# A change to a kernel

A Trainium2 kernel in Tile for eight cores. Each change is traced through the code before it is run; then its result is given, and at the end why.

## The inputs

From the reference program:

~~~python
kernel_name = 'mk_perceiver_d1_seqx_r2_eb7e4a'
~~~

The reference program's inputs, by name, type and shape, before any split over the cores:

~~~text
x: bfloat16 [8, 64, 512]
ctx_1024: bfloat16 [8, 1601, 512]
L0_xattn_Wq: bfloat16 [512, 512]
L0_xattn_bq: bfloat16 [512]
L0_xattn_Wkv: bfloat16 [512, 1024]
L0_xattn_bkv: bfloat16 [1024]
L0_xattn_Wproj: bfloat16 [512, 512]
L0_xattn_bproj: bfloat16 [512]
L0_attn_WQ: bfloat16 [16, 512, 64]
L0_attn_WK: bfloat16 [16, 512, 64]
L0_attn_WV_down: bfloat16 [16, 512, 64]
L0_attn_WV_up: bfloat16 [16, 64, 512]
L0_ffn_Wg: bfloat16 [512, 8]
L0_ffn_bg: bfloat16 [8]
L0_ffn_W1: bfloat16 [8, 512, 2048]
L0_ffn_b1: bfloat16 [8, 2048]
L0_ffn_W2: bfloat16 [8, 2048, 512]
L0_ffn_b2: bfloat16 [8, 512]
~~~

## The kernel

This version passes the check below. Parts that the changes do not touch are left out, as marked.

~~~python
from concourse import mybir
import concourse.bass as bass
BF = mybir.dt.bfloat16
F32 = mybir.dt.float32
I32 = mybir.dt.int32
ALU = mybir.AluOpType
ACT = mybir.ActivationFunctionType
AX = mybir.AxisListType
GROUPS = [list(range(8))]
RANKS = ("core_a", "core_b", "hbm")
FMIN = -3.4028234663852886e38
LN_EXP_SET = 6
CAP = 256
# ... lines 14 to 23 left out
def kernel(tc, ins, outs):
    nc = tc.nc
    V, S, G, T, SP = nc.vector, nc.scalar, nc.gpsimd, nc.tensor, nc.sync
    KG = [(1536, 1, 65), (0, 4, 128), (512, 4, 128), (1024, 4, 128)]
    with (
        tc.tile_pool(name="one", bufs=1) as one,
        tc.tile_pool(name="work", bufs=2) as work,
        tc.tile_pool(name="ps_a", bufs=2, space=bass.MemoryType.PSUM) as psa,
        tc.tile_pool(name="ps_b", bufs=2, space=bass.MemoryType.PSUM) as psb,
        tc.tile_pool(name="ps_c", bufs=2, space=bass.MemoryType.PSUM) as psc,
        tc.tile_pool(name="ps_d", bufs=1, space=bass.MemoryType.PSUM) as psd,
    ):
        def sb(name, shape, dt=BF, tag=None):
            return one.tile(shape, dt, name=name, tag=tag or name)
        def wk_(name, shape, dt=BF):
            return work.tile(shape, dt, name=name, bufs=2 if name == "cT" else 1)
        def pa(shape, dt=F32):
            return psa.tile(shape, dt, name="pa")
        def pb(shape, dt=F32):
            return psb.tile(shape, dt, name="pb")
        def pc(shape, dt=F32):
            return psc.tile(shape, dt, name="pc")
        def row(ap):
# ... lines 47 to 55 stand in the diff
        def load_ctx(g):
            r0, nt, kw = KG[g]
            SP.dma_start(out=ctx_sb[g][:], in_=ctx[r0:r0 + nt * kw, :].rearrange("(p t) d -> p t d", t=nt))
        wk = sb("wk", [128, 4, 512])
        wv = sb("wv", [128, 4, 512])
        wq = sb("wq", [128, 4, 512])
        bq = sb("bq", [1, 512])
# ... lines 63 to 65 left out
        SP.dma_start(out=x_sb[:], in_=ins["x"][0])
        load_ctx(1)
        for h in range(2):
            SP.dma_start(out=wk[:, :, 256 * h:256 * h + 256], in_=Wkv[:, :, 256 * h:256 * h + 256])
        SP.dma_start(out=wq[:], in_=ins["L0_xattn_Wq"].rearrange("(k p) c -> p k c", p=128))
        SP.dma_start(out=bq[:], in_=row(ins["L0_xattn_bq"]))
        SP.dma_start(out=wv[:], in_=Wkv[:, :, 512:1024])
# ... lines 73 to 82 stand in the diff
                SP.dma_start(out=t[:, k], in_=ins[key].rearrange("n (k p) d -> k p n d", k=4)[k])
            return t
        wU = sb("wU", [128, 8, 512])
        SP.dma_start(out=wU[:], in_=ins["L0_attn_WV_up"].rearrange("(q h) d e -> (h d) q e", h=2))
        wK = headw("wK", "L0_attn_WK")
        wQ = headw("wQ", "L0_attn_WQ")
        wD = headw("wD", "L0_attn_WV_down")
        wg = sb("wg", [128, 4, 8])
        SP.dma_start(out=wg[:], in_=ins["L0_ffn_Wg"].rearrange("(k p) e -> p k e", k=4))
        bg = sb("bg", [64, 8])
        SP.dma_start(out=bg[:], in_=row(ins["L0_ffn_bg"]).to_broadcast([64, 8]))
        w1 = sb("w1", [128, 4, 2048])
        SP.dma_start(out=w1[:], in_=ins["L0_ffn_W1"][0].rearrange("(k p) h -> p k h", k=4))
        b1 = sb("b1", [128, 16])
        SP.dma_start(out=b1[:], in_=ins["L0_ffn_b1"][0].rearrange("(p k) -> p k", k=16))
        b2 = sb("b2", [1, 512])
        SP.dma_start(out=b2[:], in_=ins["L0_ffn_b2"][:, :])
        w2 = sb("w2", [128, 16, 512])
        SP.dma_start(out=w2[:], in_=ins["L0_ffn_W2"][0].rearrange("(p k) c -> p k c", k=16))
        wz = sb("wz", [128, 128])
        V.memset(wz[:], 0.0)
# ... lines 104 to 110 stand in the diff
        eps = sb("eps", [128, 1], F32)
        G.memset(eps[:], 1e-5)
        va = []
        for g, (_, nt, kw) in enumerate(KG):
            t = sb(f"va{g}", [kw, nt, 16, 33])
            G.memset(t[:, :, :, 32:33], 1.0)
# ... lines 117 to 123 left out
        def rsqrt(out, src, bias=0.0):
            n = src.shape[0]
            S.activation(out, src, ACT.Ln, bias=eps[0:n])
            S.activation(out, out, ACT.Exp, scale=-0.5, bias=bias)
# ... lines 128 to 131 left out
        V.tensor_scalar(out=xn1[:], in0=x_sb[:], scalar1=mv1[:, 0:1], scalar2=r1[:], op0=ALU.subtract, op1=ALU.mult)
        xn1T = sb("xn1T", [128, 4, 64])
        def q_proj():
            xps = pa([128, 4, 64], BF)
            for k in range(4):
                T.transpose(xps[:, k, :], xn1[:, k * 128:(k + 1) * 128], ident[0:64, 0:64])
            V.tensor_copy(xn1T[:], xps[:])
            qps = pb([128, 4, 64])
            for m in range(4):
                for k in range(4):
# ... lines 142 to 172 stand in the diff
            cT = wk_("cT", [128, 4, 4, 128])
            for t in range(nt):
                ps = pa([128, 4, 128], BF)
                for k in range(4):
                    T.transpose(ps[:, k, 0:kw], c[:, t, k * 128:(k + 1) * 128], ident[0:kw, 0:kw])
                V.tensor_copy(cT[:, :, t, 0:kw], ps[:, :, 0:kw])
            n = nt * kw
            for m in range(4):
                ps = pb([128, 512])
# ... lines 182 to 187 left out
            for t in range(nt):
                ps = pb([128, 512])
                for k in range(4):
                    T.matmul(ps[0:kw, :], cT[:, k, t, 0:kw], wv[:, k, :], start=(k == 0), stop=(k == 3))
                V.tensor_copy(va[g][:, t, :, 0:32], ps[0:kw].rearrange("p (h d) -> p h d", d=32))
                pending.append((g, t, scores(g, t)))
                if len(pending) > 1:
                    pg, ptt, ppt = pending.pop(0)
# ... lines 196 to 201 stand in the diff
        G.tensor_copy(identf[:], ident[:])
        mean1 = sb("mean1", [128, 128])
        G.memset(mean1[:], 1.0 / 512)
        blk = sb("blk", [128, 128])
        G.memset(blk[:], 0.0)
        G.memset(blk[0:64, 0:64], 1.0)
# ... lines 208 to 211 left out
        maskT = sb("maskT", [128, 8, 64])
        G.memset(eye[:], 0.0)
        G.memset(maskT[:], 0.0)
        for h in range(2):
            hs = slice(64 * h, 64 * h + 64)
            G.affine_select(out=eye[hs], in_=eye[hs], compare_op=ALU.not_equal, fill=1.0, base=0, pattern=[[1, 64]], channel_multiplier=-1)
            G.affine_select(out=maskT[hs], in_=maskT[hs], compare_op=ALU.is_ge, fill=-1e30, base=0, pattern=[[0, 8], [-1, 64]], channel_multiplier=1)
        qk = sb("qk", [128, 8, 128])
# ... lines 220 to 222 left out
        iotaC = sb("iotaC", [128, CAP])
        G.iota(iotaC[:], pattern=[[1, CAP]], base=1, channel_multiplier=0, allow_small_or_imprecise_dtypes=True)
        upto = sb("upto", [128, 128])
        G.memset(upto[:], 1.0)
        G.affine_select(out=upto[:], in_=upto[:], compare_op=ALU.is_ge, fill=0.0, base=0, pattern=[[1, 128]], channel_multiplier=-1)
        onesb = sb("onesb", [128, 128])
        G.memset(onesb[:], 1.0)
        pid = nc.gpsimd.partition_id()
        own = sb("own", [64, 4, 128])
# ... lines 232 to 239 stand in the diff
            rm = sb(tag + "_rm", [128, n], F32)
            rmb = sb(tag + "_rmb", [128, n])
            for k in range(n):
                jk = wk_("cjunk", [128, 512])
                S.activation(jk[:], w[:, k, :], ACT.Identity, accum_out=rm[:, k:k + 1])
            V.tensor_scalar(out=rm[:], in0=rm[:], scalar1=1.0 / 512, scalar2=None, op0=ALU.mult)
# ... lines 246 to 252 left out
        wpc, wpm = centre(wp, 4, "wp")
        wUc, wUm = centre(wU, 8, "wU", 1.0 / 16)
        xb = sb("xb", [64, 512], F32)
        G.tensor_tensor(out=xb[:], in0=x_sb[:], in1=bpj[:], op=ALU.add)
        mvb = ln_stats(xb[:], 64, "xb")
        V.tensor_scalar(out=xb[:], in0=xb[:], scalar1=mvb[:, 0:1], scalar2=None, op0=ALU.subtract)
# ... lines 259 to 266 left out
            T.transpose(xrp[:, m, :], xb[:, m * 128:(m + 1) * 128], identf[0:64, 0:64])
        xrT = sb("xrT", [128, 4, 64], F32)
        V.tensor_tensor(out=xrT[:], in0=xrp[:], in1=bws[:].unsqueeze(2).to_broadcast([128, 4, 64]), op=ALU.add)
        B4 = [128, 4, 64]
        B8 = [128, 8, 64]
        rec = sb("rec", [128, 8], F32)
# ... lines 273 to 386 stand in the diff
        V.tensor_tensor(out=rrb[:], in0=rr[:], in1=dge[:], op=ALU.mult)
        nps = pc(B8)
        for i in range(4):
# ... lines 390 to 396 stand in the diff
        bad = sb("bad", [128, 3, 8], F32)
        V.tensor_scalar(out=bad[:, 0], in0=d2[:].rearrange("p a b -> p (a b)"), scalar1=DEN_LO, scalar2=None, op0=ALU.is_ge)
        V.scalar_tensor_tensor(out=bad[:, 0], in0=d2[:].rearrange("p a b -> p (a b)"), scalar=DEN_HI, in1=bad[:, 0], op0=ALU.is_le, op1=ALU.mult)
        V.tensor_scalar(out=bad[:, 1], in0=rec[:], scalar1=1.0 / DEN_HI, scalar2=None, op0=ALU.is_ge)
        V.scalar_tensor_tensor(out=bad[:, 1], in0=rec[:], scalar=1.0 / DEN_LO, in1=bad[:, 1], op0=ALU.is_le, op1=ALU.mult)
        V.tensor_scalar(out=bad[:, 2], in0=bad[:, 0], scalar1=zc[:], scalar2=None, op0=ALU.is_gt)
        V.tensor_tensor(out=bad[:, 1], in0=bad[:, 1], in1=bad[:, 2], op=ALU.min)
        okm = sb("okm", [128, 1], F32)
# ... lines 405 to 416 stand in the diff
            mg = wk_("mg", [128, 8, 4], F32)
# ... lines 418 to 458 stand in the diff
            V.tensor_reduce(out=mz[:], in_=tri[:], axis=AX.X, op=ALU.max)
            V.tensor_tensor(out=tri[:], in0=tri[:], in1=mz[:].unsqueeze(2).to_broadcast(B8), op=ALU.subtract)
            S.activation(tri[:], tri[:], ACT.Exp, scale=0.125)
# ... lines 462 to 620 stand in the diff
~~~

## The check

Each version is built for the chip and then run in the instruction-level simulator with its race detector on. The run must end, and the outputs must be finite and agree with the reference within bounds. A version can fail by a data race, a semaphore race, a deadlock, NaN or inf, wrong values, a read of memory that it has not written, or a refusal by the build. The simulator fills memory that was never written with NaN and refuses most reads of bytes that still belong to an earlier tile. Tile gives a tile its slot at its first write; tiles of one tag take their slots in the order in which the code first writes them, while other ready work may be reordered; a deadlock over slots is found when the kernel is built. The race detector takes semaphore waits and drains, with what follows from them, as order. Queue order serves between TensorE's matmuls and transposes, except in the row-tile case below; on another engine it does not order a compute instruction's write after an earlier compute instruction's read, whatever the distance. It also counts as data races, when nothing orders them, two engines on one PSUM bank and 32-partition quadrant, reads included; two matmuls from different row tiles of one tiling mode into one bank and quadrant; and two Pool instructions in which different Q7 cores both read or both write the same 16 partitions, the cores being counted from each operand's start partition. A wait on an engine's compute instruction covers its earlier compute instructions. Most reads of SBUF or PSUM bytes last written under another tensor's name are refused, padding included.

## Change 1, to the kernel above

~~~diff
--- before.py
+++ after.py
@@ -47,9 +47,9 @@
             return ap.rearrange("(o c) -> o c", o=1)
         S.add_instruction(mybir.InstLoadActFuncSet(name=nc.get_next_instruction_name(), act_func_set_id=LN_EXP_SET, engine=mybir.EngineType.Activation, ins=[], outs=[]))
         av = psd.tile([128, 2, 512], F32, name="av")
-        def keep_busy(n, w=128):
+        def keep_busy(n, rhs):
             for _ in range(n):
-                T.matmul(av[:, 0, 0:w], wz[:], wz[:, 0:w], start=True, stop=True, skip_group_check=True)
+                T.matmul(av[0:rhs.shape[0], 0, 0:rhs.shape[1]], wz[0:rhs.shape[0], 0:rhs.shape[0]], rhs, start=True, stop=True, skip_group_check=True)
         ctx = ins["ctx_1024"][0]
         Wkv = ins["L0_xattn_Wkv"].rearrange("(k p) c -> p k c", p=128)
         ctx_sb = [sb(f"ctx{g}", [kw, nt, 512]) for g, (_, nt, kw) in enumerate(KG)]
@@ -73,10 +73,14 @@
         load_ctx(2)
         load_ctx(3)
         wp = sb("wp", [128, 4, 512])
-        SP.dma_start(out=wp[:], in_=ins["L0_xattn_Wproj"].rearrange("(k p) c -> p k c", p=128))
+        wpr = ins["L0_xattn_Wproj"].rearrange("(q i d) c -> q d i c", q=4, i=4)
+        for q in range(4):
+            SP.dma_start(out=wp[32 * q:32 * q + 32], in_=wpr[q])
         SP.dma_start(out=bpj[:], in_=row(ins["L0_xattn_bproj"]).to_broadcast([64, 512]))
         bvT = sb("bvT", [128, 4])
-        SP.dma_start(out=bvT[:], in_=ins["L0_xattn_bkv"][512:1024].rearrange("(k p) -> p k", p=128))
+        bvr = ins["L0_xattn_bkv"][512:1024].rearrange("(q i d) -> q d i", q=4, i=4)
+        for q in range(4):
+            SP.dma_start(out=bvT[32 * q:32 * q + 32], in_=bvr[q])
         def headw(name, key):
             t = one.tile([128, 4, 16, 64], BF, name=name, tag=name)
             for k in range(4):
@@ -104,7 +108,7 @@
         ident = sb("ident", [128, 128])
         G.memset(ident[:], 0.0)
         G.affine_select(out=ident[:], in_=ident[:], compare_op=ALU.not_equal, fill=1.0, base=0, pattern=[[-1, 128]], channel_multiplier=1)
-        qb = sb("qb", [128, 4, 256])
+        qb = sb("qb", [128, 4, 128])
         V.memset(qb[:], 0.0)
         ones1 = sb("ones1", [1, 128])
         G.memset(ones1[:], 1.0)
@@ -142,31 +146,31 @@
                     T.matmul(qps[:, m, :], wq[:, k, m * 128:(m + 1) * 128], xn1T[:, k, :], start=(m == 0 and k == 0), stop=False, skip_group_check=True)
                 T.matmul(qps[:, m, :], bq[:, m * 128:(m + 1) * 128], ones1[:, 0:64], start=False, stop=True, skip_group_check=True)
             for j in range(4):
-                V.tensor_copy(qb[32 * j:32 * j + 32, :, 64 * j:64 * j + 64], qps[32 * j:32 * j + 32])
+                V.tensor_copy(qb[32 * j:32 * j + 32, :, 64 * (j % 2):64 * (j % 2) + 64], qps[32 * j:32 * j + 32])
         scale = 32 ** -0.5
         kT = [sb(f"kT{g}", [128, 4, nt * kw]) for g, (_, nt, kw) in enumerate(KG)]
         def scores(g, t, negmax=None):
             _, nt, kw = KG[g]
-            pt = work.tile([128, 8, 2, 64], BF, name="pt", bufs=3)
-            for hf in range(2):
-                ps = pc([128, 512])
-                for i in range(2):
-                    m = hf * 2 + i
-                    T.matmul(ps[0:kw, i * 256:(i + 1) * 256], kT[g][:, m, t * kw:(t + 1) * kw], qb[:, m, :],
-                             start=(i == 0), stop=True, skip_group_check=True)
+            pt = work.tile([128, 4, 2, 128], BF, name="pt", bufs=3)
+            ps = [pc([128, 4, 128]) for _ in range(2)]
+            for m in range(4):
+                for a in range(2):
+                    rows = slice(64 * a, 64 * a + 64)
+                    T.matmul(ps[a][0:kw, m, :], kT[g][rows, m, t * kw:(t + 1) * kw], qb[rows, m, :], start=(m == 0), stop=True, skip_group_check=True)
+            for a in range(2):
                 if negmax is not None:
                     sel, mT = negmax
-                    for i in range(4):
-                        T.matmul(ps[0:kw, i * 128:(i + 1) * 128], sel[:, hf * 4 + i, 0:kw], mT[:], start=False, stop=True, skip_group_check=True)
-                S.activation(pt[0:kw, :, hf, :], ps[0:kw].rearrange("p (q n) -> p q n", n=64), ACT.Exp, scale=scale)
+                    for m in range(4):
+                        T.matmul(ps[a][0:kw, m, :], sel[:, 2 * m + a, 0:kw], mT[:], start=False, stop=True, skip_group_check=True)
+                S.activation(pt[0:kw, :, a, :], ps[a][0:kw], ACT.Exp, scale=scale)
             return pt
         def attend(g, t, pt, first, last):
             kw = KG[g][2]
-            for pr in range(8):
-                b, q = pr // 4, pr % 4
-                T.matmul(av[:, b, q * 66:q * 66 + 66], pt[0:kw, pr].rearrange("p h n -> p (h n)"), va[g][0:kw, t, pr::8, :],
+            for p in range(8):
+                b, q = p % 2, p // 2
+                T.matmul(av[:, b, q * 66:q * 66 + 66], pt[0:kw, p // 2, p % 2, :], va[g][0:kw, t, 2 * p:2 * p + 2, :],
                          start=(first and q == 0), stop=last, skip_group_check=True)
-        keep_busy(24)
+        keep_busy(24, wz[:])
         pending = []
         for g, (_, nt, kw) in enumerate(KG):
             c = ctx_sb[g]
@@ -196,6 +200,8 @@
                     attend(pg, ptt, ppt, pg == 0, False)
         pg, ptt, ppt = pending.pop(0)
         attend(pg, ptt, ppt, False, True)
+        tiny = sb("tiny", [1, 128])
+        G.memset(tiny[:], 1e-37)
         ln8 = sb("ln8", [128, 1], F32)
         G.memset(ln8[:], -2.0794415416798357)
         identf = sb("identf", [128, 128], F32)
@@ -232,8 +238,6 @@
         G.memset(own[:], 0.0)
         ido = ident[0:64, 0:64].rearrange("p (t q) -> p t q", t=4)
         G.tensor_copy(own[:, :, bass.ds(pid * 16, 16)], ido)
-        yov = sb("yov", [128, 4, 512])
-        G.memset(yov[:], 0.0)
         pidf = sb("pidf", [128, 1], F32)
         G.tensor_copy(pidf[:], iota8[:, bass.ds(pid, 1)])
         def centre(w, n, tag, by=1.0):
@@ -273,114 +277,125 @@
         aoT = sb("aoT", [128, 2, 128])
         x1T = sb("x1T", B4, F32)
         x2T = sb("x2T", B4, F32)
-        pay = sb("pay", [64, 264], F32)
         x2c = sb("x2c", [64, 512], F32)
+        pay = sb("pay", [64, 265], F32)
         vd = sb("vd", B8)
+        x1b = sb("x1b", B4)
+        x2b = sb("x2b", B4)
         def bc(ap, n):
             return ap.unsqueeze(1).to_broadcast([ap.shape[0], n, ap.shape[1]])
         def cross_out():
             ao = wk_("ao", [128, 8, 32])
             avv = av[:, :, 0:264].rearrange("p b (q c) -> p b q c", q=4)
+            recv = rec[:].rearrange("p (b q) -> p b q", b=2)
+            V.reciprocal(recv, avv[:, :, :, 32])
             for h in range(2):
                 hs = slice(64 * h, 64 * h + 64)
-                V.reciprocal(rec[hs].rearrange("p (b q) -> p b q", b=2), avv[hs, :, :, 33 * h + 32])
                 V.tensor_tensor(out=ao[hs].rearrange("p (b q) d -> p b q d", b=2), in0=avv[hs, :, :, 33 * h:33 * h + 32],
-                                in1=rec[hs].rearrange("p (b q) -> p b q", b=2).unsqueeze(3).to_broadcast([64, 2, 4, 32]), op=ALU.mult)
-            aops = pa([128, 2, 128], BF)
+                                in1=recv[hs].unsqueeze(3).to_broadcast([64, 2, 4, 32]), op=ALU.mult)
             for b in range(2):
-                T.transpose(aops[:, b, :], ao[:, 4 * b:4 * b + 4, :].rearrange("p q d -> p (q d)"), ident[:])
-            V.tensor_copy(aoT[:, 0], aops[:, 0])
-            S.copy(aoT[:, 1], aops[:, 1])
+                aops = pa([128, 128], BF)
+                T.transpose(aops[:], ao[:, 4 * b:4 * b + 4, :].rearrange("p q d -> p (q d)"), ident[:])
+                V.tensor_scalar(out=aoT[:, b, :], in0=aops[:], scalar1=1e8, scalar2=None, op0=ALU.min)
             prj = pb(B4)
-            for i, (b, h) in enumerate([(0, 0), (0, 1), (1, 0), (1, 1)]):
+            for i in range(4):
                 for m in range(4):
-                    T.matmul(prj[:, m, :], wpc[:, 2 * h + b, m * 128:(m + 1) * 128], aoT[:, b, 64 * h:64 * h + 64],
+                    T.matmul(prj[:, m, :], wpc[:, i, m * 128:(m + 1) * 128], aoT[:, i // 2, 64 * (i % 2):64 * (i % 2) + 64],
                              start=(i == 0 and m == 0), stop=(i == 3), skip_group_check=True)
-            x1b = wk_("x1b", B4)
             V.tensor_tensor(out=x1b[:], in0=prj[:], in1=xrT[:], op=ALU.add)
             V.tensor_tensor(out=x1T[:], in0=prj[:], in1=xrT[:], op=ALU.add)
-            return x1b
-        def rstd_cols(xbf, tag):
-            sq = wk_(tag + "sq", B4)
-            S.activation(sq[:], xbf, ACT.Square)
-            vps = pa([128, 64])
+        def mean_square(sq, out, cols):
             for k in range(4):
-                T.matmul(vps[:], mean1[:], sq[:, k, :], start=(k == 0), stop=(k == 3))
-            r = wk_(tag + "r", [128, 64], F32)
-            rsqrt(r[:], vps[:])
-            return r, sq
-        def headproj(w, x1b, pool):
-            ps = pool(B8)
-            for pr in range(8):
+                T.matmul(out, sq[:, k, :], cols, start=(k == 0), stop=(k == 3)) if cols.shape[1] == 1 else \
+                    T.matmul(out, cols, sq[:, k, :], start=(k == 0), stop=(k == 3))
+        def headproj(w, ps, p0, p1, first=True):
+            for pr in range(p0, p1):
                 for k in range(4):
-                    T.matmul(ps[:, pr, :], w[:, k, 2 * pr:2 * pr + 2, :].rearrange("p n d -> p (n d)"), x1b[:, k, :],
-                             start=(pr == 0 and k == 0), stop=(k == 3), skip_group_check=True)
-            return ps
-        def finish(x1b, r2, dn):
-            dl = pb(B4)
-            for pr in range(8):
-                for m in range(4):
-                    T.matmul(dl[:, m, :], wUc[:, pr, m * 128:(m + 1) * 128], vd[:, pr, :], start=(pr == 0 and m == 0), stop=(pr == 7), skip_group_check=True)
-            x2b = wk_("x2b", B4)
-            V.tensor_tensor(out=x2b[:], in0=dl[:], in1=dn[:], op=ALU.add)
-            V.tensor_tensor(out=x2T[:], in0=dl[:], in1=dn[:], op=ALU.add)
-            sq = wk_("csq", B4)
-            S.activation(sq[:], x2b[:], ACT.Square)
-            vr = pa([64, 4])
-            for k in range(4):
-                T.matmul(vr[:, 0:1], sq[:, k, :], mean1[:, 0:1], start=(k == 0), stop=(k == 3))
-            r3 = wk_("r3", [64, 1], F32)
-            rsqrt(r3[:], vr[:, 0:1])
-            xp = pb([64, 4, 128])
-            for m in range(4):
-                T.transpose(xp[:, m, :], x2T[:, m, :], identf[:])
-            V.tensor_scalar(out=pay[:, 0:256].bitcast(BF), in0=xp[:].rearrange("p a b -> p (a b)"), scalar1=r3[:], scalar2=None, op0=ALU.mult)
-            lps = pa([64, 8])
-            for k in range(4):
-                T.matmul(lps[:], x2b[:, k, :], wg[:, k, :], start=(k == 0), stop=(k == 3))
-            V.scalar_tensor_tensor(out=pay[:, 256:264], in0=lps[:], scalar=r3[:], in1=bg[:], op0=ALU.mult, op1=ALU.add)
-            S.copy(x2c[:], xp[:].rearrange("p a b -> p (a b)"))
+                    T.matmul(ps[:, pr - p0, :], w[:, k, 2 * pr:2 * pr + 2, :].rearrange("p n d -> p (n d)"), x1b[:, k, :],
+                             start=(first and pr == p0 and k == 0), stop=(k == 3), skip_group_check=True)
         def resid(r2):
             rp = wk_("rp", [128, 64], F32)
             G.tensor_scalar(out=rp[:], in0=r2[:], scalar1=1.0, scalar2=None, op0=ALU.add)
             dn = wk_("dn", B4, F32)
             G.tensor_tensor(out=dn[:], in0=x1T[:], in1=bc(rp[:], 4), op=ALU.mult)
             return dn
-        x1b = cross_out()
+        def finish(dn, busy=None):
+            dl = pc(B4)
+            for pr in range(8):
+                for m in range(4):
+                    T.matmul(dl[:, m, :], wUc[:, pr, m * 128:(m + 1) * 128], vd[:, pr, :], start=(pr == 0 and m == 0), stop=(pr == 7), skip_group_check=True)
+            V.tensor_tensor(out=x2b[:], in0=dl[:], in1=dn[:], op=ALU.add)
+            V.tensor_tensor(out=x2T[:], in0=dl[:], in1=dn[:], op=ALU.add)
+            sq = wk_("csq", B4)
+            S.activation(sq[:], x2b[:], ACT.Square)
+            lps = pa([64, 8])
+            for k in range(4):
+                T.matmul(lps[:], x2b[:, k, :], wg[:, k, :], start=(k == 0), stop=(k == 3))
+            vr = pa([64, 4])
+            mean_square(sq, vr[:, 0:1], mean1[:, 0:1])
+            r3 = wk_("r3", [64, 1], F32)
+            rsqrt(r3[:], vr[:, 0:1])
+            xp = [pb([64, 2, 128]) for _ in range(2)]
+            for m in range(4):
+                T.transpose(xp[m // 2][:, m % 2, :], x2T[:, m, :], identf[:])
+            payb = pay[:, 0:256].bitcast(BF)
+            S.activation(payb[:, 256:512], xp[1][:].rearrange("p a b -> p (a b)"), ACT.Copy, scale=r3[:])
+            V.tensor_scalar(out=payb[:, 0:256], in0=xp[0][:].rearrange("p a b -> p (a b)"), scalar1=r3[:], scalar2=None, op0=ALU.mult)
+            V.scalar_tensor_tensor(out=pay[:, 256:264], in0=lps[:], scalar=r3[:], in1=bg[:], op0=ALU.mult, op1=ALU.add)
+            for i in range(2):
+                (V.tensor_copy, S.copy)[i](x2c[:, 256 * i:256 * i + 256], xp[i][:].rearrange("p a b -> p (a b)"))
+        keep_busy(10, wz[:])
+        cross_out()
+        qps = [pb([128, 4, 64]) for _ in range(2)]
+        kps = pc(B8)
         sT = pc(B8)
-        T.matmul(sT[:].rearrange("p a b -> p (a b)"), ident[:], maskT[:].rearrange("p a b -> p (a b)"), start=True, stop=True, skip_group_check=True)
-        kps = headproj(wK, x1b, pb)
-        r2, sq2 = rstd_cols(x1b[:], "b")
+        sTf = sT[:].rearrange("p a b -> p (a b)")
+        dps = av[:, 1, :].rearrange("p (a b) -> p a b", b=64)
+        kS = sb("kS", B8)
+        kq = sb("kq", B8, F32)
+        dT = sb("dT", B8)
+        ex = sb("ex", B8)
+        exf = ex[:].rearrange("p a b -> p (a b)")
+        rq = sb("rq", [128, 1], F32)
+        r2 = wk_("br", [128, 64], F32)
+        H = [slice(0, 4), slice(4, 8)]
+        T.matmul(sTf, ident[:], maskT[:].rearrange("p a b -> p (a b)"), start=True, stop=True, skip_group_check=True)
+        sq2 = wk_("bsq", B4)
+        S.activation(sq2[:], x1b[:], ACT.Square)
+        headproj(wQ, qps[0], 0, 4)
+        vps = pa([128, 64])
+        mean_square(sq2, vps[:], mean1[:])
         vr = pa([128, 4])
         for h in range(2):
-            for k in range(4):
-                T.matmul(vr[64 * h:64 * h + 64, 0:1], sq2[:, k, :], mean1[:, 0:1], start=(k == 0), stop=(k == 3))
-        rq = sb("rq", [128, 1], F32)
+            mean_square(sq2, vr[64 * h:64 * h + 64, 0:1], mean1[:, 0:1])
+        headproj(wQ, qps[1], 4, 8)
+        rsqrt(r2[:], vps[:])
         rsqrt(rq[:], vr[:, 0:1], ln8[:])
-        kS = sb("kS", B8)
-        V.tensor_tensor(out=kS[:], in0=kps[:], in1=bc(r2[:], 8), op=ALU.mult)
-        qps = headproj(wQ, x1b, pb)
-        V.tensor_copy(qk[0:64, :, 0:64], qps[0:64])
-        S.copy(qk[64:128, :, 64:128], qps[64:128])
-        kq = sb("kq", B8, F32)
-        V.tensor_tensor(out=kq[:], in0=qps[:], in1=kS[:], op=ALU.mult)
-        dps = headproj(wD, x1b, pb)
-        dT = sb("dT", B8)
-        V.tensor_tensor(out=dT[:], in0=dps[:], in1=bc(r2[:], 8), op=ALU.mult)
-        for pr in range(8):
-            T.matmul(sT[:, pr, :], qk[:, pr, :], kS[:, pr, :], start=False, stop=True, skip_group_check=True)
+        headproj(wK, kps, 0, 8)
+        headproj(wD, dps, 0, 8)
+        for i, cp in ((0, V.tensor_copy), (1, S.copy)):
+            for h in range(2):
+                hs = slice(64 * h, 64 * h + 64)
+                cp(qk[hs, H[i], 64 * h:64 * h + 64], qps[i][hs])
+        d2 = pa([128, 4, 2])
+        T.matmul(d2[:].rearrange("p a b -> p (a b)"), tiny[:], ones1[:, 0:8], start=True, stop=True, skip_group_check=True)
+        for i in range(2):
+            V.tensor_tensor(out=kS[:, H[i], :], in0=kps[:, H[i], :], in1=bc(r2[:], 4), op=ALU.mult)
+            for pr in range(4 * i, 4 * i + 4):
+                T.matmul(sT[:, pr, :], qk[:, pr, :], kS[:, pr, :], start=False, stop=True, skip_group_check=True)
+            S.activation(ex[:, H[i], :], sT[:, H[i], :], ACT.Exp, scale=rq[:])
+        for i in range(2):
+            V.tensor_tensor(out=kq[:, H[i], :], in0=qps[i][:], in1=kS[:, H[i], :], op=ALU.mult)
         dg = pa([128, 4, 2])
         for i in range(4):
             T.matmul(dg[:, i, :], kq[:, 2 * i:2 * i + 2, :].rearrange("p a b -> p (a b)"), blkf[:], start=(i == 0), stop=True, skip_group_check=True)
         dge = sb("dge", [128, 8], F32)
         S.activation(dge[:], dg[:].rearrange("p a b -> p (a b)"), ACT.Exp, scale=rq[:])
+        V.tensor_scalar(out=dge[:], in0=dge[:], scalar1=1e37, scalar2=None, op0=ALU.min)
+        V.tensor_tensor(out=dT[:], in0=dps, in1=bc(r2[:], 8), op=ALU.mult)
         dn = resid(r2)
-        ex = sb("ex", B8)
-        S.activation(ex[:], sT[:], ACT.Exp, scale=rq[:])
-        exf = ex[:].rearrange("p a b -> p (a b)")
-        d2 = pa([128, 4, 2])
         for i in range(4):
-            T.matmul(d2[:, i, :], exf[:, i * 128:(i + 1) * 128], blk[:, 63:65], start=(i == 0), stop=True, skip_group_check=True)
+            T.matmul(d2[:, i, :], exf[:, i * 128:(i + 1) * 128], blk[:, 63:65], start=False, stop=True, skip_group_check=True)
         rr = sb("rr", [128, 8], F32)
         V.reciprocal(rr[:], d2[:].rearrange("p a b -> p (a b)"))
         rrb = sb("rrb", [128, 8])
@@ -390,7 +405,8 @@
             for h in range(2):
                 T.matmul(nps[64 * h:64 * h + 64].rearrange("p a b -> p (a b)")[:, i * 128:(i + 1) * 128], rrb[:, 2 * i + h:2 * i + h + 1].to_broadcast([128, 64]), ident[:],
                          start=(i == 0), stop=True, skip_group_check=True)
-        V.tensor_tensor(out=vd[:], in0=nps[:], in1=dT[:], op=ALU.mult)
+            if i % 2:
+                V.tensor_tensor(out=vd[:, H[i // 2], :], in0=nps[:, H[i // 2], :], in1=dT[:, H[i // 2], :], op=ALU.mult)
         junk = sb("junk", B8)
         zc = sb("zc", [128, 1], F32)
         V.tensor_scalar(out=junk[:], in0=sT[:], scalar1=0.0, scalar2=0.0, op0=ALU.is_equal, op1=ALU.add, accum_out=zc[:])
@@ -405,12 +421,156 @@
         V.tensor_reduce(out=okm[:], in_=bad[:, 1], axis=AX.X, op=ALU.min)
         okb = sb("okb", [128, 1])
         V.tensor_copy(okb[:], okm[:])
-        fps = pa([1, 1])
-        T.matmul(fps[:], okb[:], blk[:, 0:1], start=True, stop=False)
-        T.matmul(fps[:], okb[:], blk[:, 64:65], start=False, stop=True)
+        finish(dn)
+        fps = pa([64, 1])
+        T.matmul(fps[:], onesb[:, 0:64], okb[:], start=True, stop=True)
+        V.tensor_copy(pay[:, 264:265], fps[:])
+        ev = sb("ev", [128, 4, 265], F32)
+        evb = ev[:, :, 0:256].bitcast(BF)
+        lgv = ev[:, :, 256:264]
+        m8 = sb("m8", [128, 4, 8], F32)
+        i8 = sb("i8", [128, 4, 8], mybir.dt.uint32)
+        s1 = sb("s1", [128, 4], F32)
+        sel = sb("sel", [128, 4])
+        p1 = sb("p1", [128, 4], F32)
+        gate = sb("gate", [128, 4], F32)
+        P = sb("P", [128, 4, CAP])
+        Pg = sb("Pg", [128, 4, CAP])
+        xg = sb("xg", [128, 4, CAP])
+        hT = [sb(f"hT{i}", [128, 8, CAP], tag=f"ctx{i + 1}") for i in range(2)]
+        x2n = sb("x2n", [64, 512])
+        dl9 = sb("dl9", [128, 4, 9], F32)
+        gj = sb("gj", [1, 1], F32)
+        zz4 = sb("zz4", [128, 4], F32)
+        gd = sb("gd", [128, 4], F32)
+        def exchange():
+            with tc.collective(replica_groups=GROUPS, shared_outs=[ev[:]], sems=1) as cc:
+                inc = cc.remote_dma_broadcast_einops(ev[:], pay[:], remote_sem=cc.sems[0], repeat="R (t p) f -> S (R p) t f", sizes={"t": 4, "p": 16})
+                cc.wait_inc(cc.sems[0], inc, acquire=[ev[:]])
+        def route():
+            for t in range(4):
+                V.max(out=m8[:, t, :], in_=lgv[:, t, :])
+            for t in range(4):
+                V.max_index(out=i8[:, t, :], in_max=m8[:, t, :], in_values=lgv[:, t, :])
+            V.tensor_scalar(out=s1[:], in0=i8[:, :, 0], scalar1=pidf[:], scalar2=None, op0=ALU.is_equal)
+            V.scalar_tensor_tensor(out=sel[:], in0=i8[:, :, 1], scalar=pidf[:], in1=s1[:], op0=ALU.is_equal, op1=ALU.add)
+            pos = pa([128, 4])
+            T.matmul(pos[:], upto[:], sel[:], start=True, stop=False, skip_group_check=True)
+            for t in range(1, 4):
+                T.matmul(pos[:, t:4], onesb[:], sel[:, 0:4 - t], start=False, stop=(t == 3), skip_group_check=True)
+            V.tensor_tensor(out=p1[:], in0=pos[:], in1=sel[:], op=ALU.mult)
+        def gates():
+            V.tensor_tensor(out=dl9[:, :, 0:8], in0=lgv, in1=m8[:, :, 0:1].to_broadcast([128, 4, 8]), op=ALU.subtract)
+            V.tensor_tensor(out=dl9[:, :, 8:9], in0=m8[:, :, 1:2], in1=m8[:, :, 0:1], op=ALU.subtract)
+            S.activation(dl9[:], dl9[:], ACT.Exp)
+            S.activation(gj[:], dl9[0:1, 0, 0:1], ACT.Gelu)
+            V.tensor_reduce(out=zz4[:], in_=dl9[:, :, 0:8], axis=AX.X, op=ALU.add)
+            e2 = dl9[:, :, 8]
+            V.tensor_scalar(out=gd[:], in0=e2, scalar1=1.0, scalar2=None, op0=ALU.add)
+            V.scalar_tensor_tensor(out=gd[:], in0=zz4[:], scalar=1e-12, in1=gd[:], op0=ALU.mult, op1=ALU.max)
+            V.reciprocal(gd[:], gd[:])
+            V.tensor_tensor(out=gate[:], in0=sel[:], in1=s1[:], op=ALU.subtract)
+            V.tensor_tensor(out=gate[:], in0=gate[:], in1=e2, op=ALU.mult)
+            V.tensor_tensor(out=gate[:], in0=gate[:], in1=s1[:], op=ALU.add)
+            V.tensor_tensor(out=gate[:], in0=gate[:], in1=gd[:], op=ALU.mult)
+        def gather(p):
+            for t in range(4):
+                V.tensor_scalar(out=P[:, t, :], in0=iotaC[:], scalar1=p[:, t:t + 1], scalar2=None, op0=ALU.is_equal)
+            xps = [pb([128, 2, CAP]) for _ in range(2)]
+            for t in range(4):
+                for k in range(4):
+                    T.matmul(xps[k // 2][:, k % 2, :], evb[:, t, k * 128:(k + 1) * 128], P[:, t, :],
+                             start=(t == 0 and k % 2 == 0), stop=(t == 3), skip_group_check=True)
+            V.tensor_copy(xg[:, 0:2, :], xps[0][:])
+            S.copy(xg[:, 2:4, :], xps[1][:])
+        def transposed(p, PT):
+            for t in range(4):
+                V.tensor_scalar(out=Pg[:, t, :], in0=iotaC[:], scalar1=p[:, t:t + 1], scalar2=gate[:, t:t + 1], op0=ALU.is_equal, op1=ALU.mult)
+            for c in range(2):
+                ps = pa([128, 4, 128], BF)
+                for t in range(4):
+                    T.transpose(ps[:, t, :], Pg[:, t, c * 128:(c + 1) * 128], ident[:])
+                V.tensor_copy(PT[:, c, :, :], ps[:])
+        def ffn1():
+            for m in range(16):
+                ps = (pb, pc)[m % 2]([128, CAP])
+                for k in range(4):
+                    T.matmul(ps[:], w1[:, k, m::16], xg[:, k, :], start=(k == 0), stop=(k == 3))
+                S.activation(hT[m // 8][:, m % 8, :], ps[:], ACT.Gelu, bias=b1[:, m:m + 1])
+        DH = [(0, 256), (256, 256)]
+        def ffn2(y, dh):
+            c0, n = DH[dh]
+            for c in range(2):
+                ps = pc([128, n])
+                for m in range(16):
+                    T.matmul(ps[:], hT[m // 8][:, m % 8, c * 128:(c + 1) * 128], w2[:, m, c0:c0 + n], start=(m == 0), stop=False)
+                T.matmul(ps[:], ones1[:], b2[:, c0:c0 + n], start=False, stop=True)
+                (V.tensor_copy if c else S.copy)(y[:, c, :], ps[:])
+        def residual():
+            mups = pa([64, 4])
+            for i in range(4):
+                T.matmul(mups[:, 0:1], aoT[:, i // 2, 64 * (i % 2):64 * (i % 2) + 64], wpm[:, i:i + 1], start=(i == 0), stop=False)
+            for k in range(4):
+                T.matmul(mups[:, 0:1], bvT[:, k:k + 1].to_broadcast([128, 64]), wpm[:, k:k + 1], start=False, stop=False)
+            for pr in range(8):
+                T.matmul(mups[:, 0:1], vd[:, pr, :], wUm[:, pr:pr + 1], start=False, stop=(pr == 7))
+            mu = wk_("mu", [64, 1], F32)
+            V.tensor_tensor(out=mu[:], in0=mups[:, 0:1], in1=mvb[:, 0:1], op=ALU.add)
+            V.tensor_scalar(out=x2n[:], in0=x2c[:], scalar1=mu[:], scalar2=None, op0=ALU.add)
+        def moe(name, PTs, ys):
+            n_pass = len(PTs)
+            for i in range(n_pass):
+                p = p1
+                if i:
+                    p = wk_("p2", [128, 4], F32)
+                    V.tensor_scalar(out=p[:], in0=p1[:], scalar1=float(-CAP * i), scalar2=None, op0=ALU.add)
+                gather(p)
+                ffn1()
+                transposed(p, PTs[i])
+                if n_pass > 1:
+                    for dh in range(2):
+                        ffn2(ys[i][dh], dh)
+            residual()
+            for dh, (c0, n) in enumerate(DH):
+                if n_pass == 1:
+                    ffn2(ys[0][dh], dh)
+                yy = one.tile([128, 4, n], BF, name=f"yy{dh}{name}", tag=f"yy{dh}")
+                z = one.tile([64, n], BF, name=f"z{dh}{name}", tag=f"z{dh}")
+                fin = one.tile([64, 8, n], BF, name=f"fin{dh}{name}", tag=("ctx3", "wv")[dh])
+                ps = [(pb, pc)[t % 2]([128, n]) for t in range(4)]
+                for i in range(n_pass):
+                    for c in range(2):
+                        for t in range(4):
+                            T.matmul(ps[t][:], PTs[i][:, c, t, :], ys[i][dh][:, c, :], start=(i == 0 and c == 0), stop=False)
+                for t in range(4):
+                    T.matmul(ps[t][:], own[:, t, :], x2n[:, c0:c0 + n], start=False, stop=True)
+                    (V.tensor_copy if t % 2 else S.copy)(yy[:, t, :], ps[t][:])
+                with tc.collective(replica_groups=GROUPS, shared_outs=[z[:]], shared_ins=[yy[:]], sems=1, stream=dh) as cc:
+                    inc = cc.remote_dma_broadcast_einops(z[:], yy[:], remote_sem=cc.sems[0], reduce="R (S p) t n -> S (t p) n", op=ALU.add)
+                    cc.wait_inc(cc.sems[0], inc, acquire=[z[:]], acquire_for_writing=[yy[:]])
+                with tc.collective(replica_groups=GROUPS, shared_outs=[fin[:]], sems=1, stream=dh) as cc:
+                    inc = cc.remote_dma_broadcast_einops(fin[:], z[:], remote_sem=cc.sems[0], repeat="R p f -> S p R f")
+                    cc.wait_inc(cc.sems[0], inc, acquire=[fin[:]])
+                SP.dma_start(out=outs[0][:, :, c0:c0 + n].rearrange("b p f -> p b f"), in_=fin[:])
+        PT1 = sb("PT1", [128, 2, 4, 128])
+        y1 = [sb(f"y1{dh}", [128, 2, n]) for dh, (_, n) in enumerate(DH)]
+        exchange()
+        route()
+        gates()
+        chk = sb("chk", [128, 36])
+        V.tensor_tensor(out=chk[:, 0:32].rearrange("p (t e) -> p t e", t=4), in0=lgv, in1=m8[:, :, 1:2].to_broadcast([128, 4, 8]), op=ALU.is_ge)
+        V.tensor_scalar(out=chk[:, 32:36], in0=ev[:, :, 264], scalar1=127.5, scalar2=10.0, op0=ALU.is_lt, op1=ALU.mult)
+        moe("a", [PT1], [y1])
+        cps = pa([1, 36])
+        T.matmul(cps[:], onesb[:, 0:1], chk[:], start=True, stop=True)
+        cn = sb("cn", [1, 9], F32)
+        V.tensor_reduce(out=cn[:, 0:8], in_=cps[:, 0:32].rearrange("p (t e) -> p e t", t=4), axis=AX.X, op=ALU.add)
+        V.tensor_reduce(out=cn[:, 8:9], in_=cps[:, 32:36], axis=AX.X, op=ALU.add)
+        V.tensor_scalar(out=cn[:, 8:9], in0=cn[:, 8:9], scalar1=float(CAP), scalar2=None, op0=ALU.mult)
+        cm = sb("cm", [1, 1], F32)
+        V.tensor_reduce(out=cm[:], in_=cn[:], axis=AX.X, op=ALU.max)
         flag = sb("flag", [1, 1], I32)
-        V.tensor_scalar(out=flag[:], in0=fps[:], scalar1=127.5, scalar2=None, op0=ALU.is_lt)
-        finish(x1b, r2, dn)
+        V.tensor_scalar(out=flag[:], in0=cm[:], scalar1=CAP + 0.5, scalar2=None, op0=ALU.is_gt)
         fv = nc.values_load(flag[0:1, 0:1], min_val=0, max_val=1)
         with tc.If(fv != 0):
             mx = wk_("mx", [128, 8], F32)
@@ -418,41 +578,47 @@
             for g, (_, nt, kw) in enumerate(KG):
                 for p in range(8):
                     ps = pb([128, 512])
-                    m, i = p // 2, p % 2
-                    T.matmul(ps[:, 0:nt * kw], qb[:, m, i * 128:(i + 1) * 128], kT[g][:, m, :], start=True, stop=True)
+                    rows = slice(64 * (p % 2), 64 * (p % 2) + 64)
+                    T.matmul(ps[:, 0:nt * kw], qb[rows, p // 2, :], kT[g][rows, p // 2, :], start=True, stop=True)
                     V.tensor_reduce(out=mg[:, p, g:g + 1], in_=ps[:, 0:nt * kw], axis=AX.X, op=ALU.max)
             V.tensor_reduce(out=mx[:], in_=mg[:], axis=AX.X, op=ALU.max)
             mps = pa([8, 128])
             T.transpose(mps[:], mx[:], identf[:])
             mT = wk_("mT", [8, 128])
             V.tensor_scalar(out=mT[:], in0=mps[:], scalar1=-1.0, scalar2=None, op0=ALU.mult)
-            sel = wk_("sel", [8, 8, 128])
-            V.tensor_copy(sel[:], ident[0:8, 0:8].unsqueeze(2).to_broadcast([8, 8, 128]))
+            se = wk_("se", [8, 8, 128])
+            V.tensor_copy(se[:], ident[0:8, 0:8].unsqueeze(2).to_broadcast([8, 8, 128]))
             tiles = [(g, t) for g, (_, nt, _) in enumerate(KG) for t in range(nt)]
             for i, (g, t) in enumerate(tiles):
-                attend(g, t, scores(g, t, (sel, mT)), i == 0, i == len(tiles) - 1)
-            x1c = cross_out()
-            s2, _ = rstd_cols(x1c[:], "e")
+                attend(g, t, scores(g, t, (se, mT)), i == 0, i == len(tiles) - 1)
+            cross_out()
+            sqe = wk_("bsq", B4)
+            S.activation(sqe[:], x1b[:], ACT.Square)
+            vpe = pa([128, 64])
+            mean_square(sqe, vpe[:], mean1[:])
+            s2 = wk_("br", [128, 64], F32)
+            rsqrt(s2[:], vpe[:])
             G.memset(qk[:], 0.0)
-            kps = headproj(wK, x1c, pb)
+            ke = pb(B8)
+            headproj(wK, ke, 0, 8)
             for h in range(2):
                 hs = slice(64 * h, 64 * h + 64)
-                V.tensor_tensor(out=qk[hs, :, 64 * h:64 * h + 64], in0=kps[hs], in1=bc(s2[hs], 8), op=ALU.mult)
-            qps = headproj(wQ, x1c, pb)
-            qT = wk_("qT", B8)
-            V.tensor_tensor(out=qT[:], in0=qps[:], in1=bc(s2[:], 8), op=ALU.mult)
+                V.tensor_tensor(out=qk[hs, :, 64 * h:64 * h + 64], in0=ke[hs], in1=bc(s2[hs], 8), op=ALU.mult)
+            qe = pb(B8)
+            headproj(wQ, qe, 0, 8)
+            V.tensor_tensor(out=kS[:], in0=qe[:], in1=bc(s2[:], 8), op=ALU.mult)
             sc = pc(B8)
             for pr in range(8):
-                T.matmul(sc[:, pr, :], qk[:, pr, :], qT[:, pr, :], start=(pr == 0), stop=True, skip_group_check=True)
-            dps = headproj(wD, x1c, pb)
-            dTe = wk_("dTe", B8)
-            V.tensor_tensor(out=dTe[:], in0=dps[:], in1=bc(s2[:], 8), op=ALU.mult)
-            tri = wk_("tri", B8, F32)
+                T.matmul(sc[:, pr, :], qk[:, pr, :], kS[:, pr, :], start=(pr == 0), stop=True, skip_group_check=True)
+            de = pb(B8)
+            headproj(wD, de, 0, 8)
+            V.tensor_tensor(out=dT[:], in0=de[:], in1=bc(s2[:], 8), op=ALU.mult)
+            tri = kq
             V.tensor_copy(tri[:], sc[:])
             for h in range(2):
                 hs = slice(64 * h, 64 * h + 64)
                 G.affine_select(out=tri[hs], in_=tri[hs], compare_op=ALU.is_ge, fill=0.0, base=0, pattern=[[0, 8], [1, 64]], channel_multiplier=-1)
-            zz = wk_("zz", B8, F32)
+            zz = one.tile(B8, F32, name="zz", tag="wk")
             V.tensor_scalar(out=zz[:], in0=tri[:], scalar1=0.0, scalar2=FMIN, op0=ALU.is_equal, op1=ALU.mult)
             V.tensor_tensor(out=tri[:], in0=tri[:], in1=zz[:], op=ALU.add)
             mz = wk_("mz", [128, 8], F32)
@@ -462,159 +628,14 @@
             V.tensor_reduce(out=mz[:], in_=tri[:], axis=AX.X, op=ALU.add)
             V.reciprocal(mz[:], mz[:])
             V.tensor_tensor(out=tri[:], in0=tri[:], in1=bc(eye[:], 8), op=ALU.mult)
-            rr = wk_("rr", B8)
-            V.tensor_tensor(out=rr[:], in0=tri[:], in1=mz[:].unsqueeze(2).to_broadcast(B8), op=ALU.mult)
+            V.tensor_tensor(out=ex[:], in0=tri[:], in1=mz[:].unsqueeze(2).to_broadcast(B8), op=ALU.mult)
             aps = pc(B8)
-            T.matmul(aps[:].rearrange("p a b -> p (a b)"), blk[:], rr[:].rearrange("p a b -> p (a b)"), start=True, stop=True)
-            V.tensor_tensor(out=vd[:], in0=aps[:], in1=dTe[:], op=ALU.mult)
-            finish(x1c, s2, resid(s2))
-        ev = sb("ev", [128, 4, 264], F32)
-        with tc.collective(replica_groups=GROUPS, shared_outs=[ev[:]], sems=1) as cc:
-            inc = cc.remote_dma_broadcast_einops(ev[:], pay[:], remote_sem=cc.sems[0], repeat="R (t p) f -> S (R p) t f", sizes={"t": 4, "p": 16})
-            cc.wait_inc(cc.sems[0], inc, acquire=[ev[:]])
-        lgv = ev[:, :, 256:264]
-        evb = ev[:, :, 0:256].bitcast(BF)
-        m8 = sb("m8", [128, 4, 8], F32)
-        i8 = sb("i8", [128, 4, 8], mybir.dt.uint32)
-        for t in range(4):
-            V.max(out=m8[:, t, :], in_=lgv[:, t, :])
-        for t in range(4):
-            V.max_index(out=i8[:, t, :], in_max=m8[:, t, :], in_values=lgv[:, t, :])
-        s1 = sb("s1", [128, 4], F32)
-        sel = sb("sel", [128, 4])
-        V.tensor_scalar(out=s1[:], in0=i8[:, :, 0], scalar1=pidf[:], scalar2=None, op0=ALU.is_equal)
-        V.scalar_tensor_tensor(out=sel[:], in0=i8[:, :, 1], scalar=pidf[:], in1=s1[:], op0=ALU.is_equal, op1=ALU.add)
-        pos = pa([128, 8])
-        T.matmul(pos[:, 0:4], upto[:], sel[:], start=True, stop=False, skip_group_check=True)
-        for t in range(1, 4):
-            T.matmul(pos[:, t:4], onesb[:], sel[:, 0:4 - t], start=False, stop=(t == 3), skip_group_check=True)
-        for t in range(4):
-            T.matmul(pos[:, 4:5], onesb[:], sel[:, t:t + 1], start=False, stop=(t == 3), skip_group_check=True)
-        p1 = sb("p1", [128, 4], F32)
-        V.tensor_tensor(out=p1[:], in0=pos[:, 0:4], in1=sel[:], op=ALU.mult)
-        def onehot(P, p):
-            for t in range(4):
-                V.tensor_scalar(out=P[:, t, :], in0=iotaC[:], scalar1=p[:, t:t + 1], scalar2=None, op0=ALU.is_equal)
-        def gather(P, xg):
-            xps = [pb([128, 2, CAP]) for _ in range(2)]
-            for t in range(4):
-                for k in range(4):
-                    T.matmul(xps[k // 2][:, k % 2, :], evb[:, t, k * 128:(k + 1) * 128], P[:, t, :],
-                             start=(t == 0 and k % 2 == 0), stop=(t == 3), skip_group_check=True)
-            V.tensor_copy(xg[:, 0:2, :], xps[0][:])
-            S.copy(xg[:, 2:4, :], xps[1][:])
-        def transposed(p, Pg, PT):
-            for t in range(4):
-                V.tensor_scalar(out=Pg[:, t, :], in0=iotaC[:], scalar1=p[:, t:t + 1], scalar2=gate[:, t:t + 1], op0=ALU.is_equal, op1=ALU.mult)
-            for c in range(2):
-                ps = pa([128, 4, 128], BF)
-                for t in range(4):
-                    T.transpose(ps[:, t, :], Pg[:, t, c * 128:(c + 1) * 128], ident[:])
-                V.tensor_copy(PT[:, c, :, :], ps[:])
-        def ffn1(xg, h):
-            for m in range(16):
-                ps = (pb, pc)[m % 2]([128, CAP])
-                for k in range(4):
-                    T.matmul(ps[:], w1[:, k, m::16], xg[:, k, :], start=(k == 0), stop=(k == 3))
-                S.activation(h[:, m, :], ps[:], ACT.Gelu, bias=b1[:, m:m + 1])
-        DH = [(0, 320), (320, 192)]
-        def ffn2(h, y, dh):
-            c0, n = DH[dh]
-            cols = slice(c0, c0 + n)
-            for c in range(2):
-                ps = pc([128, n])
-                for m in range(16):
-                    T.matmul(ps[:], h[:, m, c * 128:(c + 1) * 128], w2[:, m, cols], start=(m == 0), stop=False)
-                T.matmul(ps[:], ones1[:], b2[:, cols], start=False, stop=True)
-                (V.tensor_copy if c else S.copy)(y[:, c, 0:n], ps[:])
-        def scatter(PT, y, dh):
-            n = DH[dh][1]
-            ps = [(pb, pc)[t % 2]([128, n]) for t in range(4)]
-            for c in range(2):
-                for t in range(4):
-                    T.matmul(ps[t][:], PT[:, c, t, :], y[:, c, 0:n], start=(c == 0), stop=False)
-            return ps
-        gate = sb("gate", [128, 4], F32)
-        P = sb("P", [128, 4, CAP])
-        Pg = sb("Pg", [128, 4, CAP])
-        PT = sb("PT", [128, 2, 4, 128])
-        xg = sb("xg", [128, 4, CAP])
-        hT = sb("hT", [128, 16, CAP], tag="wU")
-        cnt = sb("cnt", [1, 1], I32)
-        V.tensor_copy(cnt[:], pos[0:1, 4:5])
-        onehot(P, p1)
-        def gates():
-            dl9 = wk_("dl9", [128, 4, 9], F32)
-            V.tensor_tensor(out=dl9[:, :, 0:8], in0=lgv, in1=m8[:, :, 0:1].to_broadcast([128, 4, 8]), op=ALU.subtract)
-            V.tensor_tensor(out=dl9[:, :, 8:9], in0=m8[:, :, 1:2], in1=m8[:, :, 0:1], op=ALU.subtract)
-            S.activation(dl9[:], dl9[:], ACT.Exp)
-            gj = wk_("gj", [1, 1], F32)
-            S.activation(gj[:], dl9[0:1, 0, 0:1], ACT.Gelu)
-            zz4 = wk_("zz4", [128, 4], F32)
-            V.tensor_reduce(out=zz4[:], in_=dl9[:, :, 0:8], axis=AX.X, op=ALU.add)
-            e2 = dl9[:, :, 8]
-            gd = wk_("gd", [128, 4], F32)
-            V.tensor_scalar(out=gd[:], in0=e2, scalar1=1.0, scalar2=None, op0=ALU.add)
-            V.scalar_tensor_tensor(out=gd[:], in0=zz4[:], scalar=1e-12, in1=gd[:], op0=ALU.mult, op1=ALU.max)
-            V.reciprocal(gd[:], gd[:])
-            V.tensor_tensor(out=gate[:], in0=sel[:], in1=s1[:], op=ALU.subtract)
-            V.tensor_tensor(out=gate[:], in0=gate[:], in1=e2, op=ALU.mult)
-            V.tensor_tensor(out=gate[:], in0=gate[:], in1=s1[:], op=ALU.add)
-            V.tensor_tensor(out=gate[:], in0=gate[:], in1=gd[:], op=ALU.mult)
-        y = [sb(f"y{i}", [128, 2, n]) for i, (_, n) in enumerate(DH)]
-        ncnt = nc.values_load(cnt[0:1, 0:1], min_val=0, max_val=512)
-        with tc.If(ncnt > CAP):
+            T.matmul(aps[:].rearrange("p a b -> p (a b)"), blk[:], exf, start=True, stop=True)
+            V.tensor_tensor(out=vd[:], in0=aps[:], in1=dT[:], op=ALU.mult)
+            finish(resid(s2))
+            PT2 = sb("PT2", [128, 2, 4, 128], tag="wq")
+            y2 = [sb(f"y2{dh}", [128, 2, n]) for dh, (_, n) in enumerate(DH)]
+            exchange()
+            route()
             gates()
-            p2 = wk_("p2", [128, 4], F32)
-            V.tensor_scalar(out=p2[:], in0=p1[:], scalar1=float(-CAP), scalar2=None, op0=ALU.add)
-            P2 = sb("P2", [128, 4, CAP], tag="wq")
-            PT2 = sb("PT2", [128, 2, 4, 128], tag="wk")
-            xg2 = sb("xg2", [128, 4, CAP], tag="wv")
-            h2 = sb("h2", [128, 16, CAP], tag="wD")
-            y2 = wk_("y2", [128, 2, 320])
-            onehot(P2, p2)
-            gather(P2, xg2)
-            transposed(p2, P2, PT2)
-            ffn1(xg2, h2)
-            for dh in range(2):
-                ffn2(h2, y2, dh)
-                ps = scatter(PT2, y2, dh)
-                for t in range(4):
-                    V.tensor_copy(yov[:, t, DH[dh][0]:DH[dh][0] + DH[dh][1]], ps[t][:])
-        gather(P, xg)
-        gates()
-        ffn1(xg, hT)
-        transposed(p1, Pg, PT)
-        mups = pa([64, 4])
-        i = 0
-        for b in range(2):
-            for h in range(2):
-                T.matmul(mups[:, 0:1], aoT[:, b, 64 * h:64 * h + 64], wpm[:, 2 * h + b:2 * h + b + 1], start=(i == 0), stop=False)
-                i += 1
-        for pr in range(8):
-            T.matmul(mups[:, 0:1], vd[:, pr, :], wUm[:, pr:pr + 1], start=False, stop=(pr == 7))
-        bvm = pa([64, 4])
-        for k in range(4):
-            T.matmul(bvm[:, 0:1], bvT[:, k:k + 1].to_broadcast([128, 64]), wpm[:, k:k + 1], start=(k == 0), stop=(k == 3))
-        mu = sb("mu", [64, 1], F32)
-        V.tensor_tensor(out=mu[:], in0=mups[:, 0:1], in1=mvb[:, 0:1], op=ALU.add)
-        V.tensor_tensor(out=mu[:], in0=bvm[:, 0:1], in1=mu[:], op=ALU.add)
-        x2n = sb("x2n", [64, 512])
-        V.tensor_scalar(out=x2n[:], in0=x2c[:], scalar1=mu[:], scalar2=None, op0=ALU.add)
-        for dh, (c0, n) in enumerate(DH):
-            yy = sb(f"yy{dh}", [128, 4, n])
-            z = sb(f"z{dh}", [64, n])
-            fin = one.tile([64, 8, n], BF, name=f"fin{dh}", tag=("wK", "wQ")[dh])
-            ffn2(hT, y[dh], dh)
-            ps = scatter(PT, y[dh], dh)
-            for t in range(4):
-                T.matmul(ps[t][:], ident[:], yov[:, t, c0:c0 + n], start=False, stop=False)
-                T.matmul(ps[t][:], own[:, t, :], x2n[:, c0:c0 + n], start=False, stop=True)
-                (V.tensor_copy if t % 2 else S.copy)(yy[:, t, :], ps[t][:])
-            with tc.collective(replica_groups=GROUPS, shared_outs=[z[:]], shared_ins=[yy[:]], sems=1, stream=dh) as cc:
-                inc = cc.remote_dma_broadcast_einops(z[:], yy[:], remote_sem=cc.sems[0], reduce="R (S p) t n -> S (t p) n", op=ALU.add)
-                cc.wait_inc(cc.sems[0], inc, acquire=[z[:]], acquire_for_writing=[yy[:]])
-            with tc.collective(replica_groups=GROUPS, shared_outs=[fin[:]], sems=1, stream=dh) as cc:
-                inc = cc.remote_dma_broadcast_einops(fin[:], z[:], remote_sem=cc.sems[0], repeat="R p f -> S p R f")
-                cc.wait_inc(cc.sems[0], inc, acquire=[fin[:]])
-            SP.dma_start(out=outs[0][:, :, c0:c0 + n].rearrange("b p f -> p b f"), in_=fin[:])
+            moe("b", [PT1, PT2], [y1, y2])
~~~

### Trace

1. The diff, in order.
 - `keep_busy` now takes `rhs`; it still writes `av`, index 0, with `start=True`.
 - `wp` and `bvT` are loaded with a `(q i d)` row split.
 - `qb` shrinks to 128 columns.
 - `scores` and `attend` use two 64-row tiles, two `pc` banks and a new `pt` layout.
 - `tiny` [1,128] is new and `yov` goes.
 - `keep_busy(10, wz[:])` is added in front of `cross_out()`.
 - `cross_out` takes one reciprocal and two `aops`.
 - Self-attention is split in halves. `dps` lives in `av[:, 1, :]`, and `d2` is seeded.
 - `finish` uses two `xp` banks, and `pay` has 265 columns.
 - The MoE part becomes functions; the flag is read after the first output pass, and the fallback contains a second pass.

2. Head layout. `V.tensor_copy(qb[32 * j:32 * j + 32, :, 64 * (j % 2):...])` puts head 4m+j at rows 32j, columns 64(j%2). Rows 64a to 64a+63 therefore hold heads 4m+2a and 4m+2a+1. `attend` takes p: m = p//2, a = p%2, and `va[..., 2 * p:2 * p + 2, :]`.
 - p=0: heads 0,1.
 - p=5: m=2, a=1, heads 10,11.
 - p=7: heads 14,15.
 All match 4m+2a+h.

3. Output projection. `b, q = p % 2, p // 2`, so bank b, block q holds heads 4q+2b+h. After the transpose, `aoT` row 32q+d, index b, columns 64h belongs to head 4q+(2b+h). `i // 2` and `i % 2` give i = 2b+h, and `wp[32*q:32*q+32]` from `(q i d)` holds head 4q+i at index i. `bvT` has the same split. The weights agree.

4. Do the row tiles in `scores` share a bank? Row tile 0 writes `ps[0]` and row tile 64 writes `ps[1]`, each a full 2 KiB bank ([128,4,128] F32). `start=(m == 0)` clears each bank once; m=1..3 write fresh columns with clear bits. With kw=65 only quadrants 0 to 2 are involved, and the next tile clears all four. In the fallback the `sel` matmul has 8 rows against 64, so it is a different tiling mode rather than another row tile of the same one. This place closes.

5. One reciprocal: `V.reciprocal(recv, avv[:, :, :, 32])` uses column 32 for both halves. Columns 32 and 65 of a block both come from the ones in `t[:, :, :, 32:33]`, summed with the same `pt` row. Partition n therefore has one denominator in both, and the change is equivalent.

6. PSUM slots. First writes in `pa` run aops, aops, vps, vr, d2, dg, lps, vr, fps. `d2` is held to the `bad` lines, which need `rec`, `sT` and `d2` only. The later `vr` waits for those, and `lps` waits for `r3` from that `vr`; there is no cycle. In `pc` the order is sT, kps, nps, dl: nps needs kps read by the two `kS` ops, and dl needs either sT read by `ex` and `junk` or nps read by the two `vd` ops. In `pb` the order is prj, qps[0], qps[1], then xp; qps is freed after `kq`. The banks are 2+2+2 plus two for `av`, eight in all.

7. `d2` seed: `tiny` is written by `G.memset(tiny[:], 1e-37)`, a normal bf16 number. The first matmul has `start=True` over all eight columns, so bits are set and the following `start=False` matmuls add. That closes.

8. Tags. hT[0] and hT[1] are 8*256*2 = 4096 bytes, equal to `ctx1` and `ctx2` (4*512*2). `fin0` and `fin1` are 8*256*2 = 4096 in `ctx3` and `wv`. `zz` is 2048 bytes in `wk`, and `PT2` 2048 in `wq`. All earlier readers precede them in the code.

9. The new `keep_busy(10, wz[:])`. `rhs.shape` is (128, 128), so the statement is `T.matmul(av[0:128, 0, 0:128], wz[0:128, 0:128], wz, start=True, stop=True)`. `wz` was set by `V.memset(wz[:], 0.0)`, so the product is zero. What does `av[:, 0, 0:128]` hold at this point? `attend(pg, ptt, ppt, False, True)` has just finished the accumulation there: b=0, blocks q at columns 66q to 66q+65. Block 0 occupies 0 to 65 and block 1 occupies 66 to 131. The ten matmuls stand after that `attend` and before `cross_out()` in the code.

10. Could the zero product be harmless by adding? Under the Trainium skill's PSUM page a first_mm matmul clears the written bits of the bank and overwrites the data it addresses. `start=True` is that flag, so columns 0 to 127 become 0 and are not kept. Could the scheduler move it past the reader? It is a write to the same tile that `cross_out` reads later, so Tile's dependency keeps attend, keep_busy, cross_out in this order. The earlier `keep_busy(24, wz[:])` stands before the first `attend`, whose `start=(first and q == 0)` resets the bank, so that one is harmless; this one is not.

11. What follows. `avv[:, 0, 0, 32]` is column 32 and `avv[:, 0, 1, 32]` is column 98, both below 128, so both are exactly 0 in all 128 partitions. `V.reciprocal` gives inf in `rec`. Then `ao` is 0 times inf, which is NaN, for blocks 0 and 1 in both halves, apart from block 1's columns 128 to 131, which stay finite and give inf wherever they are nonzero.

12. Does `V.tensor_scalar(... scalar1=1e8 ... op0=ALU.min)` repair it? It bounds +inf, and the Trainium skill does not say what min makes of NaN. By then inf and NaN have already been written to `rec` and `ao`, and the transpose has read them.

13. Does the fallback hide it? `bad[:, 1]` tests `rec` with `is_ge` and `is_le 1/DEN_LO`; inf fails the second, so `okm` is 0 and `chk[:, 32:36]` becomes 10. `cn[0, 8]` then exceeds CAP, and the flag is 1. The fallback re-runs `attend` with `i == 0` starting the bank and calls `cross_out()` with no keep_busy between, so `moe("b", ...)` could still write finite values. The non-finite numbers on the way remain on every run, whatever the data.

14. Remaining places. `headproj(wD, dps, 0, 8)` into bank 1 of `av` comes after cross_out's reads and is read by `dT`; Tile tracks it as one tile. `pay[:, 264:265]` is written from `fps` before `exchange()`. The `ev` views lie within 265 columns. No further fault stands out.

15. Forecast. The certain fault is the zeroing of `av[:, 0, 0:128]` between the last `attend` and `V.reciprocal`, with inf in `rec` and NaN in `ao` on every schedule. It should be met as a non-finite value. The doubt is whether only outputs are tested, since the fallback would then overwrite the result.

Verdict before the run: it produces NaN or inf (chance of passing: 17 in 100).

### Result

The version produced NaN or inf.

~~~text
concourse.bass_interp.WorkerFailure: Worker process crashed during simulation: 1 (exit code 1), 2 (exit code 1), 3 (exit code 1), 4 (exit code 1), 5 (exit code 1), 6 (exit code 1), 7 (exit code 1), 8 (exit code 1)
Worker 1 raised bass_rust.NonfiniteError: rec_918 has 4096 nonfinite elements, 25%
(The other workers' errors are in this exception's `raised`, and on stderr.)
~~~

## Trying a fix

Steps 9 to 11 found this fault. The message names `rec`, read by the `V.tensor_tensor` behind `V.reciprocal`: two zero columns, 32 and 98, give 2 of 8 entries per partition, the printed 25%. The 4096 counts the elements of `rec` read through the broadcast to [64, 2, 4, 32]: 25% of 16384, not of the tile's 1024 elements. A repair can spare columns 0 to 263.

~~~diff
--- before.py
+++ after.py
@@ -50,5 +50,5 @@
         def keep_busy(n, rhs):
             for _ in range(n):
-                T.matmul(av[0:rhs.shape[0], 0, 0:rhs.shape[1]], wz[0:rhs.shape[0], 0:rhs.shape[0]], rhs, start=True, stop=True, skip_group_check=True)
+                T.matmul(av[0:rhs.shape[0], 0, 264:264 + rhs.shape[1]], wz[0:rhs.shape[0], 0:rhs.shape[0]], rhs, start=True, stop=True, skip_group_check=True)
         ctx = ins["ctx_1024"][0]
         Wkv = ins["L0_xattn_Wkv"].rearrange("(k p) c -> p k c", p=128)
~~~

The dummy product now lands in columns 264 to 391, inside the 512 of the bank and read by nobody. `start=True` still clears the written bits of bank 0 but not its data, and the accumulation of `attend` is complete; the fallback starts the bank anew. Tile keeps the reciprocal behind these matmuls. No space is added. The main risk is a second fault in the later code, such as the fallback's collectives, which this early stop could have hidden. Chance of passing: 77 in 100.

The patched version passed the check.

The run confirms that moving the filler's output to columns 264 to 391 is enough for the check; the patched version was not run on a chip. This cures the fault: the finished sums stay intact and both `keep_busy` calls remain. Nothing of the change is given up. The forecast's second fault did not show.

## Why change 1 failed

The rule that decides the case is on the Trainium skill's PSUM page: a `first_mm` matmul clears the bank's written bits but overwrites data only where it writes. Before the change, `keep_busy` was called only ahead of the first `attend`, whose own `start` resets the bank.

On a chip the same overwrite and zero denominators would arise, so the main path is spoiled there too. Whether the fallback would then restore the output was not run.

The trace in hindsight. The trace's forecast was right, by the real cause. Steps 9 to 11 decided it, and the stop at `rec` settles step 15's doubt: intermediate tiles are tested too.

Step 11 is false in "block 1's columns 128 to 131", though blocks 0 and 1 do get NaN in both halves: `ao` reads 66 to 97 for h=0 and 99 to 130 for h=1, so the exception is columns 128 to 130, in the second half only; column 131 is never read there.

Step 13's fallback course for the failing version was not run, since the simulator stopped first.

To carry over. When a filler matmul with `start=True` is added, compare its output columns with the live columns of that bank there: a zero product overwrites finished sums instead of adding to them. If an accumulation in the bank is still open on the quadrants the filler writes, other columns do not help either, because `start=True` clears the written bits of the whole bank there and the next matmul of the open group overwrites its partial sum.
